# A change to a kernel

A Trainium2 kernel in raw Bass. Each change is traced through the code before it is run; then its result is given, and at the end why.

## The inputs

From the reference program:

~~~python
kernel_name = 'mk_gnn_resnorm_d4_gnn_r64_f66bf6'
~~~

The reference program's inputs, by name, type and shape:

~~~text
x: float32 [100000, 64]
src: int32 [25000]
dst: int32 [25000]
edge_attr_3: float32 [25000, 3]
L0_gnn_Wd1: float32 [3, 64]
L0_gnn_bd1: float32 [64]
L0_gnn_g1: float32 [64]
L0_gnn_b1: float32 [64]
L0_gnn_Wd2: float32 [64, 64]
L0_gnn_bd2: float32 [64]
L0_gnn_g2: float32 [64]
L0_gnn_b2: float32 [64]
L0_gnn_W1: float32 [64, 64]
L0_gnn_W2: float32 [64, 64]
L0_gnn_W3: float32 [64, 64]
L1_gnn_W_l: float32 [64, 64]
L1_gnn_W_r: float32 [64, 64]
L1_gnn_b: float32 [64]
L1_gnn_gamma: float32 [64]
L1_gnn_beta: float32 [64]
L2_gnn_W: float32 [1, 128]
L2_gnn_b: float32 [1]
L3_gnn_W1: float32 [128, 64]
L3_gnn_b1: float32 [128]
L3_gnn_W2: float32 [128, 128]
L3_gnn_b2: float32 [128]
L3_gnn_W3: float32 [64, 128]
L3_gnn_b3: float32 [64]
~~~

## The kernel

This version passes the check below. Parts that the changes do not touch are left out, as marked.

~~~python
import math
import concourse.bass as bass
from concourse import mybir
from contextlib import ExitStack
F32 = mybir.dt.float32
I32 = mybir.dt.int32
BF16 = mybir.dt.bfloat16
F16 = mybir.dt.float16
ALU = mybir.AluOpType
ACT = mybir.ActivationFunctionType
AX = mybir.AxisListType.X
N = 100000
# ... lines 13 to 18 left out
ITERS = -(-E // (2 * CE))
EP = ITERS * 2 * CE
NT = EP // P
# ... lines 22 to 73 left out
def build(nc, a, out):
    ctx = ExitStack()
    with ctx:
# ... lines 77 to 85 left out
        k.lastq = k.sb("lastq", [NT // 2, 2 * P])
# ... lines 87 to 146 left out
def index_stage(nc, k, a):
    Q = NT // 2
    with Stage(nc, "ix") as g:
# ... lines 150 to 156 left out
        crow = g.sb("crow", [1, 3, Q + 1]); carry = g.sb("carry", [Q, 1])
# ... lines 158 to 171 left out
        with nc.Block() as block:
# ... lines 173 to 238 left out
            def _(pe):
# ... lines 240 to 251 left out
                nc.tensor.matmul(pc[:, :], crow[:, 2, 0:Q], k.ones[0:1, 0:1], start=True, stop=True).then_inc(dturned, 1)
# ... lines 253 to 271 left out
            def _(dve):
                v = nc.vector
                dve.wait_ge(ends_in, 96)
                v.tensor_tensor(k.lastq[:, :], ends[:, 0, :], ends[:, 1, :], ALU.not_equal).then_inc(esteps, 1)
# ... lines 276 to 280 left out
                v.tensor_copy(endf[:, 3, :], k.lastq[:, :])
                v.tensor_scalar(endf[:, 1, :], k.lastq[:, :], -float(NONE), float(NONE), ALU.mult,
# ... lines 283 to 291 left out
                v.scalar_tensor_tensor(jump[:, :], endf[:, 0, :], 1.0, k.lastq[:, :], ALU.add, ALU.mult).then_inc(marked, 1)
# ... lines 293 to 308 left out
                v.memset(crow[:, 2, 0:1], 0.0)
# ... lines 310 to 314 left out
                for n in range(2):
                    i = v.tensor_copy(crow[:, n, 0:Q], pr[n][:, :])
                i.then_inc(dsteps, 1)
                dve.wait_ge(dsteps, 2)
                v.tensor_tensor_scan(crow[:, 2, 1:Q + 1], crow[:, 1, 0:Q], crow[:, 0, 0:Q], 0.0, ALU.mult, ALU.add)\
# ... lines 320 to 368 left out
def reuse(eng, sem, value):
    if not (isinstance(value, int) and value == 0):
        eng.wait_ge(sem, value)
# ... lines 372 to 400 left out
def edge_stage(nc, k, a):
    UNITS = 2 * ITERS
    HALF = CE // 2
    with Stage(nc, "mg") as g:
# ... lines 405 to 420 left out
        zero = g.sb("zero", [1, 2 * NT])
# ... lines 422 to 425 left out
        names = ("wide_blank", "wide_in", "ones_in", "attr_in", "blank", "summed_w", "centered_w", "w_turned", "w_flat", "w_inner", "blocks",
                 "inner_in", "product", "prod", "var", "clamped", "ln", "rstd", "scaled0",
                 "first", "gelu1", "second", "added", "sq", "sumsq", "var_ln", "dev", "scaled", "turned", "gelu2",
# ... lines 429 to 432 left out
        with nc.Block() as block:
# ... lines 434 to 466 left out
            def _(pe):
# ... lines 468 to 506 left out
                t.matmul(prn[:, :, :].rearrange("p n a -> p (n a)"), zero[:, 0:P], zero[:, :], start=True, stop=False,
# ... lines 508 to 513 left out
                for c in range(QUARTER + 1):
                    if c < QUARTER:
                        reuse(pe, e["prod"], max(0, c - 1))
                        t.matmul(pD[c % 2][0:100, :], inner[:, :], attr[0:100, c * CE:c * CE + CE], start=True, stop=True)\
                            .then_inc(e["product"], 1)
# ... lines 519 to 537 left out
                for j in range(ITERS):
                    for hf in range(2):
                        m = 2 * j + hf
                        pe.wait_ge(e["scaled"], m + 1)
# ... lines 542 to 603 left out
            def _(dve):
# ... lines 605 to 628 left out
                def sums(j):
                    for hf in range(2):
                        m = 2 * j + hf
                        dve.wait_ge(e["sq"], m + 1)
                        v.tensor_reduce(out=q[:, m * CT:(m + 1) * CT], in_=groups(zq[hf][:, :], CT), op=ALU.add,
                                        axis=AX).then_inc(e["sumsq"], 1)
# ... lines 635 to 641 left out
                v.memset(zero[:, :], 0.0).then_inc(e["zero_in"], 1)
# ... lines 643 to 657 left out
                for c in range(QUARTER + 2):
                    if c < QUARTER:
                        dve.wait_ge(e["product"], c + 1)
# ... lines 661 to 667 left out
                for j in range(ITERS):
# ... lines 669 to 673 left out
                    if j:
                        sums(j - 1)
                    equal(j)
                sums(ITERS - 1)
                dve.wait_ge(e["dev"], 1)
                def scale(j):
                    for hf in range(2):
                        m = 2 * j + hf
                        reuse(dve, e["turned"], max(0, m - 1))
                        v.tensor_tensor(groups(zn[hf][:, :], CT), groups(k.z[:, m * HALF:(m + 1) * HALF], CT),
                                        over(q[:, m * CT:(m + 1) * CT], C), ALU.mult).then_inc(e["scaled"], 1)
# ... lines 685 to 705 left out
class NodeLane:
# ... lines 707 to 718 left out
    def parts(self, i, b):
        return D_REST if isinstance(i, int) and self.first + i == NODE_PAIRS - 1 and b == 1 else P
# ... lines 721 to 725 left out
    def sp_load(self, sp, i, w):
        for b in range(2):
            p = self.parts(i, b)
            if not isinstance(i, int) or i >= 2:
# ... lines 730 to 786 left out
    def dve_norm(self, dve, i, w):
        d = self.d
        for b in range(2):
            p = self.parts(i, b)
            dve.wait_ge(d["dev"], last_of(i, b))
            if not isinstance(i, int) or i >= 1:
# ... lines 793 to 814 left out
    def act_flat(self, act, i, b):
        d = self.d
        if self.parts(i, b) == P:
            act.wait_ge(d["turned"], last_of(i, b))
            if not isinstance(i, int) or i >= 1:
                act.wait_ge(self.turned_out[b], 16 * i)
            self.nc.scalar.activation(self.ZT[b][:, :], self.pXT[:, :], ACT.Copy).then_inc(d["flat"], 1)
def attention_stage(nc, k, a):
    with Stage(nc, "at") as g:
# ... lines 824 to 837 left out
        Q = pairs("Q", [P, 2 * CT * C])
# ... lines 839 to 845 left out
        zero = g.sb("zero", [1, 2 * (P + 1)])
# ... lines 847 to 853 left out
        e = {n: g.sem(n) for n in ("starts", "turned", "ends", "anew", "products", "maxed", "diffs", "weights", "decay", "weighed", "summed", "back",
                                   "shifted", "ratio", "added", "sum", "cen", "sq", "sumsq", "ln", "dev", "norm", "masked",
                                   "gram", "lnsum", "sums", "zsum", "zcen", "zsq", "zsumsq", "zln", "zdev", "znorm")}
# ... lines 857 to 859 left out
        with nc.Block() as block:
            @block.gpsimd
            def _(pool):
                bound = pool.to_reg(N - 1)
                def gather(q, w, more=True):
                    for b in range(2):
# ... lines 866 to 868 left out
                        if b == 0 and more:
# ... lines 870 to 875 left out
                with pool.Fori(0, ITERS // 2 - 1) as j:
                    gather(2 * j + 2, 0)
                    gather(2 * j + 3, 1)
                gather(ITERS - 1, 0, more=False)
            @block.sync
            def _(sp):
# ... lines 882 to 890 left out
                def step(q, r, w, more=True):
                    if q is not None and more:
                        lane.sp_load(sp, q + 1, 1 - w)
                    if r is not None:
                        lane.sp_store(sp, r)
                    edges(q, r)
                    if r is not None:
                        lane.sp_store_turned(sp, r)
# ... lines 899 to 902 left out
                with sp.Fori(0, ITERS // 2 - 2) as j:
# ... lines 904 to 906 left out
                step(ITERS - 1, ITERS - 2, 0, more=False)
# ... lines 908 to 913 left out
            def _(pe):
# ... lines 915 to 960 left out
                t.matmul(pG[:, :, :].rearrange("p n f -> p (n f)"), zero[:, 0:P], zero[:, :], start=True, stop=False,
# ... lines 962 to 965 left out
            def _(act):
                s = nc.scalar
                s.preload_act_table_set(LN_EXP)
                def step(q, r, w):
# ... lines 970 to 995 left out
                    for b in second:
                        act.wait_ge(e["lnsum"], last_of(r, b))
                        s.activation(D[b][:, :], D[b][:, :], ACT.Exp, scale=-1.0).then_inc(e["sums"], 1)
# ... lines 999 to 1020 left out
                by_step(act, step)
            @block.vector
            def _(dve):
# ... lines 1024 to 1035 left out
                v.memset(zero[:, :], 0.0).then_inc(e["starts"], 1)
# ... lines 1037 to 1039 left out
                def step(q, r, w):
# ... lines 1041 to 1081 left out
                    for b in second:
                        dve.wait_ge(e["sums"], last_of(r, b))
# ... lines 1084 to 1118 left out
                by_step(dve, step)
# ... lines 1120 to 1134 left out
def by_step(eng, step):
    assert ITERS % 2 == 1
    step(0, None, 0)
    step(1, 0, 1)
    step(2, 1, 0)
    with eng.Fori(0, ITERS // 2 - 1) as j:
        step(2 * j + 3, 2 * j + 2, 1)
        step(2 * j + 4, 2 * j + 3, 0)
    step(None, ITERS - 1, 1)
# ... lines 1144 to 1149 left out
def by_ring(eng, step):
# ... lines 1151 to 1153 left out
    with eng.Fori(0, ITERS // 2 - 1) as j:
        step(2 * j + 3, 1)
        step(2 * j + 4, 0)
def by_two(eng, step):
    step(0, 0)
    step(1, 1)
    with eng.Fori(0, ITERS // 2 - 1) as j:
# ... lines 1161 to 1163 left out
def again(q):
    return not isinstance(q, int) or q >= 2
def stage_columns(nc, cols, w, columns, staged, q):
    nc.gpsimd.tensor_copy(cols[w][:, :], columns[:, bass.ds(2 * CT * q, 2 * CT)]).then_inc(staged, 1)
def gather_rows(nc, pool, cols, passed, table, slot, turned, got, bound, q, w, b):
    if not isinstance(q, int) or q >= 2:
# ... lines 1170 to 1176 left out
def gather_loop(nc, pool, k, cols, staged, passed, table, slot, turned, got, bound):
    def step(q, w, more=True):
        pool.wait_ge(staged, q + 1)
        gather_rows(nc, pool, cols, passed, table, slot, turned, got, bound, q, w, 0)
        if more:
            if not isinstance(q, int) or q >= 1:
                for b in range(2):
                    pool.wait_ge(got[1 - w][b], ring_count(q - 1, 1 - w, 16 * CT))
            stage_columns(nc, cols, 1 - w, k.pos, staged, q + 1)
        gather_rows(nc, pool, cols, passed, table, slot, turned, got, bound, q, w, 1)
# ... lines 1187 to 1189 left out
    with pool.Fori(0, ITERS // 2 - 2) as j:
# ... lines 1191 to 1193 left out
    step(ITERS - 1, 0, more=False)
def dense_rows(ap, c):
    first = N - DN if isinstance(c, int) and c == D_FULL else c * DN
# ... lines 1197 to 1199 left out
class DenseLane:
    def __init__(self, nc, g, k, n):
# ... lines 1202 to 1218 left out
        self.e = {m: g.sem(f"{m}{n}") for m in (
            "turned", "flat", "product", "relu", "sq", "sums", "clamped", "ln", "inv", "upright", "scaled", "mixed2",
            "sq2", "sumsq2", "ln2", "dev2", "norm2", "turned3", "flat3", "first", "hid", "second", "deep", "third", "zflat", "zback",
            "max", "less", "exp", "esum", "erec", "soft", "mixed4", "sq4", "sumsq4", "ln4", "dev4", "norm4")}
    def sp_load(self, sp, i, w, c):
        if not isinstance(i, int) or i >= 2:
            sp.wait_ge(self.e["mixed2"], i - 1)
        sp.dma_start(self.X[w][:, :], dense_rows(self.k.x1, c)).then_inc(self.x_in[w], 16)
        if not isinstance(c, int) or c < D_FULL:
# ... lines 1228 to 1231 left out
    def pe_turn(self, pe, i, w):
        t, e = self.nc.tensor, self.e
        pe.wait_ge(self.x_in[w], 8 * i + (8 if w else 16))
        reuse(pe, e["scaled"], i)
# ... lines 1236 to 1238 left out
    def act_flat(self, act, i, w):
        e = self.e
        act.wait_ge(e["turned"], 1)
        reuse(act, e["product"], i)
        self.nc.scalar.activation(self.XF[w][:, :], self.pY[:, :], ACT.Copy).then_inc(e["flat"], 1)
    def pe_product(self, pe, i, w, c):
        e = self.e
        if isinstance(c, int) and c == D_FULL:
            pe.wait_ge(e["flat"], 1)
        else:
            pe.wait_ge(self.xf_in[w], 8 * i + (8 if w else 16))
            reuse(pe, e["scaled"], i)
        self.nc.tensor.matmul(self.pY[:, :], self.k.wbn_r[:, :], self.XF[w][:, :], start=True, stop=True)\
            .then_inc(e["product"], 1)
    def act_relu(self, act, i):
        e = self.e
        act.wait_ge(e["product"], i + 1)
        reuse(act, e["upright"], i)
        self.nc.scalar.activation(self.U[:, :], self.pY[:, :], ACT.Relu, bias=self.k.col[:, 7:8]).then_inc(e["relu"], 1)
    def act_square(self, act, i):
        e = self.e
        act.wait_ge(e["relu"], i + 1)
        reuse(act, e["sums"], i)
        self.nc.scalar.activation(self.Q[:, :], self.U[:, :], ACT.Square).then_inc(e["sq"], 1)
    def pe_sums(self, pe, i):
# ... lines 1264 to 1268 left out
        s.then_inc(e["sums"], 1)
    def dve_clamp(self, dve, i):
        e = self.e
        dve.wait_ge(e["sums"], i + 1)
# ... lines 1273 to 1275 left out
    def pe_upright(self, pe, i):
# ... lines 1277 to 1281 left out
        s.then_inc(e["upright"], 1)
    def act_log(self, act, i):
        e, st, s = self.e, self.st, self.nc.scalar
        act.wait_ge(e["clamped"], i + 1)
        reuse(act, e["scaled"], i)
# ... lines 1287 to 1291 left out
    def dve_scale(self, dve, i):
        e, G = self.e, NODE_ROWS
        dve.wait_ge(e["upright"], i + 1)
        dve.wait_ge(e["inv"], i + 1)
        self.nc.vector.tensor_tensor(groups(self.T[:, :], G), groups(self.pY[:, :], G), over(self.st[:, 1, :], C),
                                     ALU.mult).then_inc(e["scaled"], 1)
    def dve_mix2(self, dve, i, w):
        e = self.e
        dve.wait_ge(e["scaled"], i + 1)
        reuse(dve, e["sq2"], i)
        self.nc.vector.tensor_tensor(self.Y[:, :], self.T[:, :], self.X[w][:, :], ALU.add).then_inc(e["mixed2"], 1)
    def act_square2(self, act, i):
        e = self.e
        act.wait_ge(e["mixed2"], i + 1)
        reuse(act, e["sumsq2"], i)
        self.nc.scalar.activation(self.R[:, :], self.Y[:, :], ACT.Square).then_inc(e["sq2"], 1)
    def dve_sumsq2(self, dve, i):
# ... lines 1309 to 1311 left out
        self.nc.vector.tensor_reduce(out=self.st[:, 2, :], in_=groups(self.R[:, :], NODE_ROWS), op=ALU.add, axis=AX)\
            .then_inc(e["sumsq2"], 1)
    def act_log2(self, act, i):
        e, st, s = self.e, self.st, self.nc.scalar
        act.wait_ge(e["sumsq2"], i + 1)
# ... lines 1317 to 1323 left out
    def dve_norm2(self, dve, i, w):
        e, G = self.e, NODE_ROWS
        dve.wait_ge(e["dev2"], i + 1)
        if not isinstance(i, int) or i >= 2:
# ... lines 1328 to 1445 left out
class LaneOrder:
# ... lines 1447 to 1450 left out
    def run(self, eng, step):
# ... lines 1452 to 1454 left out
        with eng.Fori(0, (last - 2) // 2) as j:
# ... lines 1456 to 1459 left out
    def run_queue(self, sp, step):
# ... lines 1461 to 1463 left out
        with sp.Fori(0, even // 2 - 1) as j:
# ... lines 1465 to 1468 left out
    def load(self, sp, i, w):
        if not isinstance(i, int) or i < self.count:
            self.lane.sp_load(sp, i, w, i + self.first)
    def store(self, sp, i, out):
        if not isinstance(i, int) or 0 <= i < self.count:
# ... lines 1474 to 1476 left out
def override_rows(nc, pool, k, table, width, idx, landing, sems, trips, bound):
    gp = nc.gpsimd
    with pool.Fori(0, trips) as j:
# ... lines 1480 to 1492 left out
def mean_stage(nc, k, a):
    with Stage(nc, "me") as g:
# ... lines 1495 to 1503 left out
        zero = g.sb("zero", [1, 2 * (P + 1)])
# ... lines 1505 to 1513 left out
        def by_node_step(eng, step):
# ... lines 1515 to 1517 left out
            with eng.Fori(0, ITERS // 2 - 3) as j:
# ... lines 1519 to 1522 left out
        def beside(q):
            return not isinstance(q, int) or q < count
        with nc.Block() as block:
# ... lines 1526 to 1531 left out
            def _(sp):
# ... lines 1533 to 1537 left out
                def step(q, r, w):
                    if not isinstance(q, int) or q + 1 < count:
                        lane.sp_load(sp, q + 1, 1 - w)
                    if r is not None:
                        lane.sp_store(sp, r)
                    for b in range(2):
                        sp.wait_ge(e["mean"], last_of(q, b))
                        sp.dma_start(one(by_chunk(k.agg), 2 * q + b), ends(X[w][b])[:, :, 1, :])\
                            .then_inc(agg_out[w][b], 16)
                    if not isinstance(q, int) or q + 2 < ITERS:
                        own_rows(q + 2, w)
                    if r is not None:
                        lane.sp_store_turned(sp, r)
# ... lines 1551 to 1559 left out
            def _(pe):
# ... lines 1561 to 1563 left out
                t.matmul(pG[:, :, :].rearrange("p n f -> p (n f)"), zero[:, 0:P], zero[:, :], start=True, stop=False,
# ... lines 1565 to 1596 left out
                def step(q, r, w):
                    if beside(q):
                        lane.act_square(act, q, w)
                    if r is not None:
                        lane.act_flat(act, r, 0)
                        lane.act_flat(act, r, 1)
                    if beside(q):
                        lane.act_dev(act, q)
                by_node_step(act, step)
            @block.vector
            def _(dve):
# ... lines 1608 to 1611 left out
                v.memset(zero[:, :], 0.0).then_inc(e["starts"], 1)
# ... lines 1613 to 1661 left out
        mean, ex2, var, scale, shift = (r[:, n, :] for n in range(5))
# ... lines 1663 to 1717 left out
def update_stage(nc, k):
    Q2 = NT // 2
    G = 2 * CT
    with Stage(nc, "up") as g:
# ... lines 1722 to 1727 left out
        Q = pairs("Q", [P, G * C])
# ... lines 1729 to 1736 left out
        more = g.sb("more", [Q2, 2 * P]); cum = g.sb("cum", [Q2, 2 * P])
        zero = g.sb("zero", [Q2, 2 * P])
        crow = g.sb("crow", [1, 4, Q2 + 1])
# ... lines 1740 to 1743 left out
        pT = g.ps("pT", [Q2, 1])
        x_in = [g.pair(f"x_in{w}_") for w in range(2)]
        x2_out = g.pair("x2_out"); s3_out = g.pair("s3_out")
        names = ("turned", "flat", "product", "relu", "sq", "sums", "clamped", "ln", "inv", "upright", "scaled", "mixed",
                 "sq2", "sumsq2", "ln2", "dev2", "ln3", "dev3", "norm2", "norm3", "weighed", "dot", "passed", "tail_pe",
                 "tail", "ready")
        e = {n: g.sem(n) for n in names}
        with nc.Block() as block:
            @block.sync
            def _(sp):
# ... lines 1754 to 1761 left out
                def store(q):
                    for b in range(2):
# ... lines 1764 to 1767 left out
                        sp.wait_ge(e["norm3"], last_of(q, b))
                        sp.dma_start(one(by_chunk(k.t3), 2 * q + (b + 2 * ITERS)), groups(S3[b][:, :], CT)).then_inc(s3_out[b], 16)
                for q in range(2):
                    load(q, q, used=False)
                with sp.Fori(0, ITERS // 2 - 1) as j:
                    for w in range(2):
                        load(2 * j + (w + 2), w)
                        store(2 * j + w)
                load(ITERS - 1, 0)
                for q in range(ITERS - 3, ITERS):
                    store(q)
                for b in range(2):
                    sp.wait_ge(x2_out[b], 32 * ITERS)
                    sp.wait_ge(s3_out[b], 16 * ITERS)
            @block.tensor
            def _(pe):
                t = nc.tensor
                def turn(q, w, b):
                    pe.wait_ge(x_in[w][b], ring_uses(q, w, 48))
                    reuse(pe, e["flat"], 2 * q)
                    for n in range(CT):
                        t.transpose(pX[b][:, n * P:n * P + P], X[w][b][:, n * P:n * P + P], k.ident[:, :])
                    for n in range(CT // 2):
                        i = t.transpose(pX[b][:, (CT + n) * P:(CT + n) * P + P], R[w][b][:, n * P:n * P + P],
                                        k.ident[:, :])
# ... lines 1793 to 1799 stand in the diff
                                 start=True, stop=True)
                    t.matmul(pU[b][:, 2 * P:4 * P], k.wbn_r[:, :], XF[b][:, CE:CE + 2 * P], start=True, stop=True)\
                        .then_inc(e["product"], 1)
                def sums(q, b):
                    pe.wait_ge(e["sq"], last_of(q, b))
                    for n in range(CT):
                        i = t.matmul(pU[b][:, 2 * n:2 * n + 2], Q[b][:, n * P:n * P + P], k.halves[:, :],
                                     start=True, stop=True)
                    i.then_inc(e["sums"], 1)
                def upright(q, b):
                    pe.wait_ge(e["clamped"], last_of(q, b))
                    for n in range(CT):
# ... lines 1812 to 1827 stand in the diff
                                    dot[:, :].rearrange("p (q h) -> p h q", h=2)[:, h, :], k.ident[:, :])
                i.then_inc(e["tail_pe"], 1)
                pe.wait_ge(e["tail"], 5)
                t.matmul(pU[0][0:1, 0:Q2], dq[:, 0:1], k.ident[0:Q2, 0:Q2], start=True, stop=True)
                t.matmul(pU[1][0:1, 0:Q2], cum[:, 0:1], k.ident[0:Q2, 0:Q2], start=True, stop=True)\
                    .then_inc(e["tail_pe"], 1)
                pe.wait_ge(e["tail"], 8)
                t.matmul(pT[:, :], crow[:, 2, 1:Q2 + 1], k.ones[0:1, 0:1], start=True, stop=True)\
                    .then_inc(e["tail_pe"], 1)
            @block.scalar
            def _(act):
                s = nc.scalar
                s.preload_act_table_set(LN_EXP)
                def flat(q, b):
                    act.wait_ge(e["turned"], last_of(q, b))
                    reuse(act, e["product"], 2 * q)
                    s.activation(XF[b][:, :], pX[b][:, 0:6 * P], ACT.Copy).then_inc(e["flat"], 1)
                def relu(q, b):
                    act.wait_ge(e["product"], last_of(q, b))
                    reuse(act, e["upright"], 2 * q)
                    s.activation(U[b][:, :], pU[b][:, :], ACT.Relu, bias=k.col[:, 7:8]).then_inc(e["relu"], 1)
                def square(q, b):
                    act.wait_ge(e["relu"], last_of(q, b))
                    reuse(act, e["sums"], 2 * q)
                    s.activation(Q[b][:, :], U[b][:, :], ACT.Square).then_inc(e["sq"], 1)
                def inverse(q, b):
                    act.wait_ge(e["clamped"], last_of(q, b))
                    reuse(act, e["scaled"], 2 * q)
# ... lines 1856 to 1859 left out
                def square2(r, b):
                    act.wait_ge(e["mixed"], last_of(r, b))
                    reuse(act, e["sumsq2"], 2 * r)
                    s.activation(QY[b][:, :], Y[b][:, :], ACT.Square).then_inc(e["sq2"], 1)
                def dev(r, b):
                    act.wait_ge(e["sumsq2"], last_of(r, b))
                    reuse(act, e["norm2"], 2 * r)
                    reuse(act, e["norm3"], 2 * r)
# ... lines 1868 to 1875 left out
                def step(q, r, w):
                    if q is not None:
                        flat(q, 0)
                        flat(q, 1)
                    if r is not None:
                        square2(r, 0)
                    if q is not None:
                        relu(q, 0)
                        square(q, 0)
                    if r is not None:
                        square2(r, 1)
                    if q is not None:
                        relu(q, 1)
                        square(q, 1)
                    if r is not None:
                        dev(r, 0)
                    if q is not None:
                        inverse(q, 0)
                    if r is not None:
                        dev(r, 1)
                    if q is not None:
                        inverse(q, 1)
                by_step(act, step)
            @block.vector
            def _(dve):
                v = nc.vector
                def clamp(q, b):
                    dve.wait_ge(e["sums"], last_of(q, b))
                    reuse(dve, e["ln"], 2 * q)
                    v.tensor_scalar(st[b][:, 0, :], pU[b][:, 0:G], 1e-24, None, ALU.max).then_inc(e["clamped"], 1)
                def scale(q, b):
                    dve.wait_ge(e["upright"], last_of(q, b))
                    dve.wait_ge(e["inv"], last_of(q, b))
                    reuse(dve, e["mixed"], 2 * q)
                    v.tensor_tensor(groups(T[b][:, :], G), groups(pU[b][:, :], G), over(st[b][:, 1, :], C), ALU.mult)\
                        .then_inc(e["scaled"], 1)
# ... lines 1912 to 1917 stand in the diff
                def sumsq2(r, b):
                    dve.wait_ge(e["sq2"], last_of(r, b))
                    reuse(dve, e["ln3"], 2 * r)
                    v.tensor_reduce(out=st[b][:, 2, :], in_=groups(QY[b][:, :], G), op=ALU.add, axis=AX)\
                        .then_inc(e["sumsq2"], 1)
                def norm(r, b):
                    dve.wait_ge(e["dev2"], last_of(r, b))
                    reuse(dve, x2_out[b], 32 * r)
                    v.tensor_tensor(groups(X2[b][:, :], G), groups(Y[b][:, :], G), over(st[b][:, 3, :], C), ALU.mult)\
                        .then_inc(e["norm2"], 1)
                    dve.wait_ge(e["dev3"], last_of(r, b))
                    reuse(dve, s3_out[b], 16 * r)
                    v.tensor_tensor(groups(S3[b][:, :], CT), groups(Y[b][:, CT * C:], CT), over(sc[b][:, :], C), ALU.mult)\
                        .then_inc(e["norm3"], 1)
                def weigh(r, b):
                    dve.wait_ge(e["norm2"], last_of(r, b))
                    v.tensor_tensor(groups(WT[b][:, :], CT), groups(X2[b][:, 0:CT * C], CT),
                                    k.w_att_d[:, :].unsqueeze(1).to_broadcast([P, CT, C]), ALU.mult)\
                        .then_inc(e["weighed"], 1)
                def dots(r, b):
                    dve.wait_ge(e["weighed"], last_of(r, b))
                    dve.sem_inc(e["passed"], 1)
                    v.tensor_reduce(out=dot[:, bass.ds((2 * r + b) * CT, CT)], in_=groups(WT[b][:, :], CT),
                                    op=ALU.add, axis=AX).then_inc(e["dot"], 1)
# ... lines 1942 to 1971 stand in the diff
                v.tensor_tensor(dq[:, :], pX[0][0:Q2, 0:2 * P], k.lastq[:, :], ALU.mult).then_inc(e["tail"], 2)
                dve.wait_ge(e["tail"], 3)
                v.tensor_tensor_scan(left(cum[:, :]), left(more[:, :]), left(zero[:, :]), 1.0, ALU.mult, ALU.add)\
                    .then_inc(e["tail"], 1)
                v.tensor_tensor_scan(left(dq[:, :]), left(more[:, :]), left(dq[:, :]), 0.0, ALU.mult, ALU.add)\
                    .then_inc(e["tail"], 1)
                dve.wait_ge(e["tail_pe"], 2)
                v.tensor_copy(crow[:, 0, 0:Q2], pU[0][0:1, 0:Q2])
                v.tensor_copy(crow[:, 1, 0:Q2], pU[1][0:1, 0:Q2]).then_inc(e["tail"], 1)
                dve.wait_ge(e["tail"], 6)
                v.tensor_tensor_scan(left(crow[:, 2, 0:Q2]), left(crow[:, 1, 0:Q2]), left(crow[:, 0, 0:Q2]), 0.0,
                                     ALU.mult, ALU.add).then_inc(e["tail"], 1)
                dve.wait_ge(e["tail"], 7)
                v.tensor_scalar(dq[:, :], dq[:, :], k.b_att[0:Q2, 0:1], None, ALU.add).then_inc(e["tail"], 1)
                dve.wait_ge(e["tail"], 8)
                dve.wait_ge(e["tail_pe"], 3)
                v.tensor_copy(more[:, 0:1], pT[:, :]).then_inc(e["tail"], 1)
                dve.wait_ge(e["tail"], 9)
                v.scalar_tensor_tensor(dq[:, :], cum[:, :], more[:, 0:1], dq[:, :], ALU.mult, ALU.add)\
                    .then_inc(e["ready"], 1)
def attention2_stage(nc, k):
    Q2 = NT // 2
    G = 2 * CT
    with Stage(nc, "a2") as g:
# ... lines 1996 to 2005 left out
        more, ahead, behind, cumf, cumb, pre_f, pre_b, zero, lg, mf, mb, top, ex, sf, sb_, al = (
            g.sb(n, [Q2, 2 * P]) for n in ("more", "ahead", "behind", "cumf", "cumb", "pre_f", "pre_b", "zero",
                                           "lg", "mf", "mb", "top", "ex", "sf", "sb", "al"))
        row_ = {n: g.sb("row_" + n, [1, Q2 + 1]) for n in ("allf", "allb", "addf", "addb", "endf", "endb", "maxf", "maxb",
                                                          "sumf", "sumb")}
        cc = g.sb("cc", [Q2, 4])
        pQ = g.ps("pQ", [Q2, 2 * P])
        pr = [g.ps(f"pr{n}", [1, Q2]) for n in range(2)]
        pc = g.ps("pc", [Q2, 2])
# ... lines 2015 to 2017 left out
        e = {n: g.sem(n) for n in ("starts", "steps", "weighed", "pe_mid", "exped", "alpha", "scaled", "turned",
                                   "summed", "back", "sq", "sumsq", "ln", "dev", "norm", "over")}
        left = lambda ap: ap[:, ::-1]
        with nc.Block() as block:
            @block.sync
            def _(sp):
# ... lines 2024 to 2034 left out
                with sp.Fori(0, ITERS // 2 - 1) as j:
# ... lines 2036 to 2045 left out
            def _(pe):
                t = nc.tensor
                pe.wait_ge(e["starts"], 8)
                t.matmul(pr[0][:, :], cumf[:, 2 * P - 1:2 * P], k.ident[0:Q2, 0:Q2], start=True, stop=True)
                t.matmul(pr[1][:, :], cumb[:, 0:1], k.ident[0:Q2, 0:Q2], start=True, stop=True).then_inc(e["pe_mid"], 1)
# ... lines 2051 to 2054 left out
                for base, ends_, rows_in in ((4, (mf, mb), ("maxf", "maxb")), (13, (sf, sb_), ("sumf", "sumb"))):
                    pe.wait_ge(e["steps"], base)
                    t.matmul(pr[0][:, :], ends_[0][:, 2 * P - 1:2 * P], k.ident[0:Q2, 0:Q2], start=True, stop=True)
                    t.matmul(pr[1][:, :], ends_[1][:, 0:1], k.ident[0:Q2, 0:Q2], start=True, stop=True)\
                        .then_inc(e["pe_mid"], 1)
                    pe.wait_ge(e["steps"], base + 4)
                    t.matmul(pc[:, 0:1], row_[rows_in[0]][:, 0:Q2], k.ones[0:1, 0:1], start=True, stop=True)
                    t.matmul(pc[:, 1:2], row_[rows_in[1]][:, 1:Q2 + 1], k.ones[0:1, 0:1], start=True, stop=True)\
                        .then_inc(e["pe_mid"], 1)
                pe.wait_ge(e["alpha"], 1)
                for h in range(2):
                    i = t.transpose(pA[0][:, h * Q2:h * Q2 + Q2], al[:, h * P:h * P + P], k.ident[0:Q2, 0:Q2])
                i.then_inc(e["pe_mid"], 1)
                def turn(q, w):
                    pe.wait_ge(e["scaled"], q + 1)
                    for b in range(2):
                        if not isinstance(q, int) or q >= 1:
                            pe.wait_ge(e["summed"], 2 * q + (b - 1))
                        for n in range(CT):
                            m = (b * CT + n) * C
                            i = t.matmul(pA[b][0:C, n * P:n * P + P], WS[w][:, m:m + C], k.ident[:, :],
                                         start=True, stop=True)
                        i.then_inc(e["turned"], 1)
                def back(q, w):
                    pe.wait_ge(own_in[w], ring_uses(q, w, 16))
                    if not isinstance(q, int) or q >= 2:
# ... lines 2081 to 2090 left out
                def step(q, r, w):
                    if q is not None:
                        turn(q, w)
                        back(q, w)
                pe.wait_ge(e["alpha"], 2)
                by_step(pe, step)
            @block.scalar
            def _(act):
# ... lines 2099 to 2102 left out
                def step(q, r, w):
                    if q is None:
                        return
                    act.wait_ge(e["back"], q + 1)
                    reuse(act, e["sumsq"], q)
                    s.activation(QY[:, :], pB[w][:, :], ACT.Square).then_inc(e["sq"], 1)
                    act.wait_ge(e["sumsq"], q + 1)
                    reuse(act, e["over"], q)
                    s.activation(st[:, 1, :], st[:, 0, :], ACT.Ln, scale=1.0 / C, bias=k.eps[:, 0:1]).then_inc(e["ln"], 1)
                    act.wait_ge(e["ln"], q + 1)
                    s.activation(st[:, 1, :], st[:, 1, :], ACT.Exp, scale=-0.5).then_inc(e["dev"], 1)
                by_step(act, step)
            @block.vector
            def _(dve):
                v = nc.vector
                v.memset(zero[:, :], 0.0).then_inc(e["starts"], 1)
                v.tensor_scalar(more[:, :], k.lastq[:, :], -1.0, 1.0, ALU.mult, ALU.add).then_inc(e["starts"], 1)
                v.tensor_scalar(ahead[:, :], k.sameq[:, :], BIG, -BIG, ALU.mult, ALU.add).then_inc(e["starts"], 1)
                v.tensor_scalar(behind[:, :], k.lastq[:, :], -BIG, None, ALU.mult).then_inc(e["starts"], 1)
                dve.wait_ge(e["starts"], 4)
                v.tensor_tensor_scan(cumf[:, :], k.sameq[:, :], zero[:, :], 1.0, ALU.mult, ALU.add).then_inc(e["starts"], 1)
                v.tensor_tensor_scan(left(cumb[:, :]), left(more[:, :]), left(zero[:, :]), 1.0, ALU.mult, ALU.add)\
                    .then_inc(e["starts"], 1)
                for n, x in (("maxf", 0), ("maxb", Q2)):
                    v.memset(row_[n][:, x:x + 1], -BIG)
                for n, x in (("sumf", 0), ("sumb", Q2)):
# ... lines 2129 to 2134 left out
                v.tensor_copy(row_["allf"][:, 0:Q2], pr[0][:, :]).then_inc(e["starts"], 1)
                v.tensor_copy(row_["allb"][:, 0:Q2], pr[1][:, :]).then_inc(e["starts"], 1)
                dve.wait_ge(e["starts"], 10)
                v.tensor_scalar(row_["addf"][:, 0:Q2], row_["allf"][:, 0:Q2], BIG, -BIG, ALU.mult, ALU.add)
                v.tensor_scalar(row_["addb"][:, 0:Q2], row_["allb"][:, 0:Q2], BIG, -BIG, ALU.mult, ALU.add)\
# ... lines 2140 to 2149 left out
                def carries(seen, n, maskf, maskb, rowf, rowb, start, op0, op1):
                    dve.wait_ge(e["pe_mid"], seen)
                    v.tensor_copy(row_["endf"][:, 0:Q2], pr[0][:, :]).then_inc(e["steps"], 1)
                    v.tensor_copy(row_["endb"][:, 0:Q2], pr[1][:, :]).then_inc(e["steps"], 1)
                    dve.wait_ge(e["steps"], n + 2)
                    v.tensor_tensor_scan(row_[rowf][:, 1:Q2 + 1], row_[maskf][:, 0:Q2], row_["endf"][:, 0:Q2], start,
                                         op0, op1).then_inc(e["steps"], 1)
                    v.tensor_tensor_scan(left(row_[rowb][:, 0:Q2]), left(row_[maskb][:, 0:Q2]),
                                         left(row_["endb"][:, 0:Q2]), start, op0, op1).then_inc(e["steps"], 1)
# ... lines 2159 to 2172 left out
                v.tensor_tensor_scan(left(sb_[:, :]), left(more[:, :]), left(ex[:, :]), 0.0, ALU.mult, ALU.add)\
# ... lines 2174 to 2194 left out
                def scale(q, w):
                    if not isinstance(q, int) or q >= 2:
                        dve.wait_ge(e["turned"], 2 * q - 2)
                    v.tensor_tensor(groups(WS[w][:, :], G), groups(rows[:, bass.ds(q * (G * C), G * C)], G),
                                    over(alpha[:, bass.ds(q * G, G)], C), ALU.mult).then_inc(e["scaled"], 1)
# ... lines 2200 to 2205 left out
                def step(q, r, w):
                    if q is not None:
                        scale(q, w)
                    if r is not None:
                        dve.wait_ge(e["sq"], r + 1)
                        reuse(dve, e["ln"], r)
                        v.tensor_reduce(out=st[:, 0, :], in_=groups(QY[:, :], G), op=ALU.add, axis=AX)\
                            .then_inc(e["sumsq"], 1)
                    if q is not None:
                        total(q, 0)
                    if r is not None:
                        dve.wait_ge(e["dev"], r + 1)
                        if not isinstance(r, int) or r >= 2:
                            dve.wait_ge(x3_out[1 - w], ring_uses(r, 1 - w, 16) - 16)
                        v.tensor_tensor(groups(X3[1 - w][:, :], G), groups(pB[1 - w][:, :], G), over(st[:, 1, :], C),
                                        ALU.mult).then_inc(e["norm"], 1)
                    if q is not None:
                        total(q, 1)
                    if r is not None:
                        dve.wait_ge(e["norm"], r + 1)
                        if not isinstance(r, int) or r >= 2:
                            dve.wait_ge(d3_out[1 - w], ring_uses(r, 1 - w, 16) - 16)
                        v.tensor_tensor(groups(D3[1 - w][:, :], G), groups(X3[1 - w][:, :], G),
                                        over(k.dinv[:, bass.ds(r * G, G)], C), ALU.mult).then_inc(e["over"], 1)
                by_step(dve, step)
def gcn1_stage(nc, k, out):
    with Stage(nc, "g1") as g:
# ... lines 2233 to 2247 left out
        with nc.Block() as block:
# ... lines 2249 to 2254 left out
            def _(sp):
# ... lines 2256 to 2274 left out
                def step(q, w):
                    more = not isinstance(q, int) or q + 2 < ITERS
                    if more:
                        load(q + 2, w)
                    beside.load(sp, q + 2, w)
                    if more:
                        row_in(q + 2, w)
                    store(q)
                    beside.store(sp, q - 2, out)
# ... lines 2284 to 2293 left out
            def _(pe):
                t = nc.tensor
                b1 = k.parts[:, 0:H]
                def turn(q, w, b):
                    pe.wait_ge(got[w][b], ring_count(q, w, 16 * CT))
                    pe.wait_ge(own_in[w][b], ring_count(q, w, 32))
                    reuse(pe, e["flat"], 2 * q)
                    for n in range(CT):
                        i = t.transpose(pA[b][:, n * P:n * P + P], W[w][b][:, n * P:n * P + P], k.ident[:, :])
                    i.then_inc(e["turned"], 1)
# ... lines 2304 to 2322 left out
                def step(q, w, x, y, z):
                    turn(q, w, 0)
                    if x is not None:
                        lane.pe_product(pe, x, w, None)
                    turn(q, w, 1)
                    source(q, w, 0)
                    if y is not None:
                        lane.pe_turn3(pe, y, 1 - w)
                    if x is not None:
                        lane.pe_sums(pe, x)
                    if y is not None:
                        lane.pe_first(pe, y)
                    source(q, w, 1)
                    if x is not None:
                        lane.pe_upright(pe, x)
                    if y is not None:
                        lane.pe_second(pe, y)
                    target(q, w, 0)
                    if y is not None:
                        lane.pe_third(pe, y)
                    target(q, w, 1)
                    if y is not None:
                        lane.pe_zback(pe, y)
# ... lines 2346 to 2443 left out
def gcn2_stage(nc, k, out):
    with Stage(nc, "g2") as g:
# ... lines 2446 to 2465 left out
        with nc.Block() as block:
# ... lines 2467 to 2472 left out
            def _(sp):
# ... lines 2474 to 2489 left out
                def step(q, w):
                    more = not isinstance(q, int) or q + 2 < ITERS
                    if more:
                        own_rows(q + 2, w)
                    beside.load(sp, q + 2, w)
                    store(q)
                    beside.store(sp, q - 2, out)
# ... lines 2497 to 2640 left out
                def scale(q, b):
                    dve.wait_ge(e["third_d"], last_of(q, b))
                    reuse(dve, zd_out[b], 16 * q)
                    v.tensor_tensor(groups(Z[b][:, 0:CT * C], CT), groups(pD[b][:, 0:CT * C], CT),
                                    over(k.dinv2[:, bass.ds((2 * q + b) * CT, CT)], C), ALU.mult)\
                        .then_inc(e["z_d"], 1)
# ... lines 2647 to 2675 left out
def output_stage(nc, k, out):
    with Stage(nc, "ou") as g:
# ... lines 2678 to 2685 left out
        Q = pairs("Q", [P, CT * C])
# ... lines 2687 to 2697 left out
        e = {n: g.sem(n) for n in ("starts", "turned", "flat", "summed", "totals", "kept", "max", "less", "scaled", "exp",
                                   "esum", "erec", "soft", "mixed", "sq", "sumsq", "ln", "dev", "norm")}
        with nc.Block() as block:
            @block.gpsimd
            def _(pool):
                in_tables, in_out = pool.to_reg(2 * EP - 1), pool.to_reg(N - 1)
                def scatter(q, w):
                    pool.wait_ge(sent, q + 1)
                    for b in range(2):
# ... lines 2707 to 2714 left out
                        if b == 0 and not (isinstance(q, int) and q == ITERS - 1):
                            if not isinstance(q, int) or q >= 1:
# ... lines 2717 to 2724 left out
                with pool.Fori(0, ITERS // 2 - 1) as j:
# ... lines 2726 to 2733 left out
            def _(sp):
# ... lines 2735 to 2752 left out
                def step(q, w):
                    more = not isinstance(q, int) or q + 2 < ITERS
                    if more:
                        load(q + 2, w)
                    beside.load(sp, q + 2, w)
                    if more:
                        row_in(q + 2, w)
                    beside.store(sp, q - 2, out)
# ... lines 2761 to 2767 left out
                with sp.Fori(0, ITERS // 2 - 1) as j:
# ... lines 2769 to 2772 left out
            def _(pe):
# ... lines 2774 to 2776 left out
                def turn(q, w, b):
                    pe.wait_ge(got[w][b], ring_count(q, w, 16 * CT))
                    pe.wait_ge(own_in[w][b], ring_count(q, w, 32))
                    reuse(pe, e["summed"], 2 * q)
                    reuse(pe, e["flat"], 2 * q)
                    for n in range(CT):
                        i = t.transpose(pA[b][:, n * P:n * P + P], W[w][b][:, n * P:n * P + P], k.ident[:, :])
                    i.then_inc(e["turned"], 1)
# ... lines 2785 to 2795 left out
                def step(q, w, x, y, z):
                    if x is not None:
                        lane.pe_product(pe, x, w, None)
                    turn(q, w, 0)
                    turn(q, w, 1)
                    if y is not None:
                        lane.pe_turn3(pe, y, 1 - w)
                    if x is not None:
                        lane.pe_sums(pe, x)
                    if y is not None:
                        lane.pe_first(pe, y)
                    if x is not None:
                        lane.pe_upright(pe, x)
                    if y is not None:
                        lane.pe_second(pe, y)
                    total(q, w, 0)
                    if y is not None:
                        lane.pe_third(pe, y)
                    total(q, w, 1)
                    if y is not None:
                        lane.pe_zback(pe, y)
                beside.run(pe, step)
            @block.scalar
            def _(act):
# ... lines 2820 to 2862 left out
                def finish(q, w):
                    for b in range(2):
                        act.wait_ge(e["scaled"], last_of(q, b))
# ... lines 2866 to 2879 left out
            def _(dve):
# ... lines 2881 to 2920 left out
                def finish(q, w):
# ... lines 2922 to 2929 left out
                    for b in range(2):
                        dve.wait_ge(e["less"], last_of(q, b))
                        v.tensor_tensor(O4(b), O4(b), over(k.dinv[:, bass.ds((2 * q + b) * CT, CT)], C),
                                        ALU.mult).then_inc(e["scaled"], 1)
# ... lines 2934 to 2959 left out
def dense_stage(nc, k, out):
    G = NODE_ROWS
    with Stage(nc, "de") as g:
# ... lines 2963 to 2970 left out
        def run(eng, step):
# ... lines 2972 to 2974 left out
            with eng.Fori(0, pairs // 2 - 2) as j:
# ... lines 2976 to 2981 left out
        with nc.Block() as block:
            @block.gpsimd
            def _(pool):
# ... lines 2985 to 2989 left out
                def gather(q, w, h):
                    if not isinstance(q, int) or q >= 1:
                        pool.wait_ge(kept[h], q)
                    pool.sem_inc(passed, 1)
                    for t in range(CT):
# ... lines 2995 to 2998 left out
                        if t == 1:
                            if h == 1:
                                keep(q, 0)
                            elif not isinstance(q, int) or q >= 1:
                                keep(q - 1, 1)
                def step(q, w):
                    pool.wait_ge(staged, q + 1)
                    gather(q, w, 0)
                    if not isinstance(q, int) or q < ITERS - 1:
                        stage_columns(nc, cols, 1 - w, k.pos, staged, q + 1)
                    gather(q, w, 1)
                stage_columns(nc, cols, 0, k.pos, staged, 0)
                step(0, 0)
                with pool.Fori(0, ITERS // 2 - 1) as j:
# ... lines 3013 to 3018 left out
            def _(sp):
# ... lines 3020 to 3022 left out
                def store(i):
                    a.sp_store(sp, i, 2 * i + BLOCKS_BESIDE, out)
                    if isinstance(i, int) and i == pairs - 1:
# ... lines 3026 to 3029 left out
                with sp.Fori(0, pairs // 2 - 2) as j:
# ... lines 3031 to 3040 left out
            def _(pe):
                def step(q, r, s, w):
                    if q is not None:
                        if isinstance(q, int) and q == pairs - 1:
# ... lines 3045 to 3070 left out
            def _(act):
                nc.scalar.preload_act_table_set(LN_EXP)
                def step(q, r, s, w):
                    if isinstance(q, int) and q == pairs - 1:
# ... lines 3075 to 3129 left out
            def _(dve):
# ... lines 3131 to 3169 left out
                def dots(q):
                    for h in range(2):
                        dve.wait_ge(kept[h], q + 1)
                    if not isinstance(q, int) or q >= 1:
# ... lines 3174 to 3186 left out
                with dve.Fori(0, trips) as j:
# ... lines 3188 to 3223 left out
~~~

## The check

Each version is built for the chip and then run in the instruction-level simulator with its race detector on. The run must end, and the outputs must be finite and agree with the reference within bounds. A version can fail by a data race, a semaphore race, a deadlock, NaN or inf, wrong values, a read of memory that it has not written, or a refusal by the build. The simulator fills memory that was never written with NaN and refuses most reads of bytes that still belong to an earlier tile.

## Change 1, to the kernel above

~~~diff
--- before.py
+++ after.py
@@ -1793,7 +1793,8 @@
                     i.then_inc(e["turned"], 1)
                 def product(q, b):
                     pe.wait_ge(e["flat"], last_of(q, b))
-                    reuse(pe, e["scaled"], 2 * q)
+                    if not isinstance(q, int) or q >= 1:
+                        pe.wait_ge(e["scaled"], 2 * q + (b - 1))
                     own = XF[b][:, 0:CE].rearrange("p (j h e) -> p h j e", h=2, e=P)
                     for h in range(2):
                         t.matmul(groups(pU[b][C * h:C * h + C, 0:2 * P], 2), k.wbn[:, :], own[:, h, :, :],
@@ -1812,16 +1813,24 @@
                         i = t.matmul(pU[b][:, n * P:n * P + P], U[b][:, n * P:n * P + P], k.center[:, :],
                                      start=True, stop=True)
                     i.then_inc(e["upright"], 1)
-                def step(q, r, w):
-                    if q is not None:
-                        turn(q, w, 0)
-                        turn(q, w, 1)
-                        product(q, 0)
-                        product(q, 1)
-                        for b in range(2):
-                            sums(q, b)
-                            upright(q, b)
-                by_step(pe, step)
+                def step(q, w, more=True):
+                    product(q, 0)
+                    product(q, 1)
+                    if more:
+                        turn(q + 1, 1 - w, 0)
+                        turn(q + 1, 1 - w, 1)
+                    for b in range(2):
+                        sums(q, b)
+                    for b in range(2):
+                        upright(q, b)
+                turn(0, 0, 0)
+                turn(0, 0, 1)
+                step(0, 0)
+                step(1, 1)
+                with pe.Fori(0, ITERS // 2 - 1) as j:
+                    step(2 * j + 2, 0)
+                    step(2 * j + 3, 1)
+                step(ITERS - 1, 0, more=False)
                 pe.wait_ge(e["dot"], 2 * ITERS)
                 for h in range(2):
                     i = t.transpose(pX[0][0:Q2, h * P:h * P + P],
@@ -1912,6 +1921,8 @@
                 def mix(q, w, b):
                     dve.wait_ge(e["scaled"], last_of(q, b))
                     reuse(dve, e["sq2"], 2 * q)
+                    if not isinstance(q, int) or q >= 1:
+                        dve.wait_ge(e["norm3"], 2 * q + (b - 1))
                     v.tensor_tensor(groups(Y[b][:, 0:CT * C], CT), groups(T[b][:, 0:CT * C], CT),
                                     ends(X[w][b])[:, :, 0, :], ALU.add)
                     v.tensor_tensor(Y[b][:, CT * C:], T[b][:, CT * C:], R[w][b][:, :], ALU.add).then_inc(e["mixed"], 1)
@@ -1942,30 +1953,25 @@
                 def step(q, r, w):
                     if r is not None:
                         sumsq2(r, 0)
+                        sumsq2(r, 1)
                     if q is not None:
                         clamp(q, 0)
-                    if r is not None:
-                        sumsq2(r, 1)
-                    if q is not None:
                         clamp(q, 1)
                     if r is not None:
                         norm(r, 0)
-                        weigh(r, 0)
                     if q is not None:
                         scale(q, 0)
+                        scale(q, 1)
                         mix(q, w, 0)
                     if r is not None:
                         norm(r, 1)
+                        weigh(r, 0)
+                    if q is not None:
+                        mix(q, w, 1)
+                    if r is not None:
                         weigh(r, 1)
                         dots(r, 0)
-                    if q is not None:
-                        scale(q, 1)
-                        mix(q, w, 1)
-                    if r is not None:
                         dots(r, 1)
-                v.memset(zero[:, :], 0.0)
-                v.memset(crow[:, 2, Q2:Q2 + 1], 0.0)
-                v.tensor_scalar(more[:, :], k.lastq[:, :], -1.0, 1.0, ALU.mult, ALU.add).then_inc(e["tail"], 1)
                 by_step(dve, step)
                 left = lambda ap: ap[:, ::-1]
                 dve.wait_ge(e["tail_pe"], 1)
~~~

### Trace

1. The hunks, in order.
 - Hunk 1: in PE `product(q, b)`, the wait on `scaled` goes from `2 * q` for both halves to `2 * q + (b - 1)` for q >= 1. It touches `pU[b]`.
 - Hunk 2: PE `step` no longer runs through `by_step`. `turn` of the next trip moves behind `product`, and both `sums` precede both `upright`. It touches `pX`, `pU`, `turned`, `product`, `sums` and `upright`.
 - Hunk 3: `mix` gains a wait on `norm3`. It touches `Y[b]`.
 - Hunk 4: DVE `step` is reordered, and three setup lines before `by_step(dve, step)` go: the memset of `zero`, the memset of `crow[:, 2, Q2:Q2 + 1]`, and the `tensor_scalar` into `more` with `.then_inc(e["tail"], 1)`.

2. Hunk 1. Is `pU[b]` free when `product(q, b)` starts? Its last reader is `scale(q - 1, b)`, which increments `scaled`. DVE issues `scale(q,0)` then `scale(q,1)` each step, so the increment of `scale(q-1, b)` brings the count to 2(q-1) + b + 1 = 2q + b - 1. For q = 1: b = 0 waits 1, b = 1 waits 2. For q = 5: 9 and 10. These equal the needed counts. The other readers, `relu` and `clamp`, come earlier in the same chain, because `upright` waits `clamped` and `scale` waits `upright`. While `product(q,0)` writes `pU[0]`, DVE may still read `pU[1]`. `upright` fills CT chunks of P columns and `product` writes up to column 4P, so each half covers 512 fp32, which is a whole 2 KiB bank by the Trainium skill's PSUM page. The two halves are separate tensors and so do not share a bank. Closed.

3. Hunk 2, trips. ITERS is odd (`assert ITERS % 2 == 1`). The order is `turn(0)`, `step(0,0)`, `step(1,1)`, then the loop with `step(2j+2,0)` and `step(2j+3,1)`. The last trip is j = ITERS//2 - 2, which ends at step ITERS-2 and turns ITERS-1 with w = 0. Then comes `step(ITERS - 1, 0, more=False)`. Each q is turned once and multiplied once, and slot `1 - w` has the parity of q + 1.

4. Does the early `turn(q+1)` overwrite `pX` still being read? It waits `flat` >= 2(q+1), which covers both `flat` calls of q. `product(q,1)` has already waited `last_of(q, 1)`, the same number. `flat(q+1, b)` waits `product` >= 2(q+1), so `XF` is not rewritten under `product(q)`. Closed by `reuse(act, e["product"], 2 * q)`.

5. Can the early `turn` close a cycle with the loads? PE step q needs load(q+1). On the sync queue, load(q+1) stands behind `store(q-2)`, which waits `norm3` of q-2. DVE does that in step q-1, with r = q-2. DVE step q-1 needs the uprights of q-1, from PE step q-1. The wait inside `load` is left out. A release of X by `mix(q-1)` would also belong to DVE step q-1. No edge points back to PE step q in the printed lines.

6. Does `sums(q,1)` before `upright(q,0)` block anything? `sums(q,1)` waits `sq` of (q,1). ACT reaches that after `square2(r,1)` and `relu(q,1)`. `square2(r,1)` waits `mixed(r,1)`, done at DVE step r. `relu(q,1)` waits only `product(q,1)` and `upright` >= 2q, from the preceding trip. None of these needs `upright(q,0)`. `sums` waits `sq`, which follows `relu` on ACT, so its overwriting of `pU[b]` is ordered. `upright(q,b)` waits `clamped(q,b)`, so the clamp has read `pU[b]`.

7. Hunk 4's order against ACT, in a middle step q = 4, r = 3. ACT runs `flat`, `square2(3,0)`, `relu`/`square` of (4,0), `square2(3,1)`, `relu`/`square` of (4,1), `dev(3,0)`, `inverse(4,0)`, `dev(3,1)`, `inverse(4,1)`. DVE runs both `sumsq2(3)`, both `clamp(4)`, `norm(3,0)`, both `scale(4)`, `mix(4,0)`, `norm(3,1)`, `weigh(3,0)`, `mix(4,1)`, then `weigh(3,1)` and both `dots`. `scale(4,1)` now stands before `norm(3,1)`. It needs `inverse(4,1)`, behind `dev(3,1)`, whose printed waits are `sumsq2` at 8 and `norm2`, `norm3` at 6; both norms of r = 2 are done. So no cycle appears.

8. Hunk 3: is `Y[b]` free? `mix(4,0)` waits `norm3` >= 7, which is `norm(3,0)`. `mix(4,1)` waits 8, which is `norm(3,1)`. Both are issued earlier on the same queue, so the counts are reachable and neither wait can hang. `weigh(3,0)` waits `norm2` >= 7, already given by `norm(3,0)`. `dots(3,b)` waits `weighed` at 7 and 8, both preceding on the queue. Closed.

9. Now the three removed lines. The old hunk spans lines 1942 to 1971, so the `tensor_scalar` printed at 1968 is the removed one. The hunk offsets are +9 before `mix` and +11 at `step`, which the printed additions and deletions explain, so no line is moved elsewhere. The question is what the loss does to `tail`.

10. The `tail` count in the original: `more` 1; `dq` multiply +2 makes 3, and DVE waits 3; the two scans make 5, and PE waits 5; the `crow` copies make 6, waited as 6; the row scan makes 7, waited as 7; the bias add makes 8, waited as 8; the `more` copy makes 9, waited as 9. The printed increments account for every wait exactly, with the removed line as the first unit.

11. The same walk after the change. After the trips, PE waits `dot` >= 2 * ITERS; `dots` gives one per half, so that is met, and `tail_pe` becomes 1. DVE passes `dve.wait_ge(e["tail_pe"], 1)`. The multiply into `dq` increments by 2, so `tail` stands at 2. Next is `dve.wait_ge(e["tail"], 3)`. Every later `tail` increment is on DVE behind this wait. PE issues nothing towards `tail`; it waits at `pe.wait_ge(e["tail"], 5)`. The value stays 2 for ever. An unseen increment elsewhere would have made the original waits loose, which the exact count in step 10 speaks against.

12. The other consequence is that `more`, `zero` and the last element of `crow` row 2 have no writer before the scans. Their first reads, `left(more[:, :])` and `left(zero[:, :])`, stand behind the wait for 3, so the unwritten read is not reached before the stall.

13. Weighing: the reordered loop closes on its printed counts, hunks 1 and 3 exactly. The missing `tail` increment stops DVE at the wait for 3 and PE at the wait for 5 on every schedule. The unwritten `more` and `zero` would be the second fault, shielded by that wait. The forecast is a hang in the tail of the update stage.

Verdict before the run: it deadlocks (chance of passing: 2 in 100).

### Result

The version deadlocked.

~~~text
DeadlockException: Deadlock detected!
simulate(): machine quiescent with 23 timeline(s) still parked — deadlock:
  Core 0: DVE waits for an instruction of its own.
  The program has branches, so an instruction said to be still to come may never run.
  Core 0: DVE is stuck at I-9350 (TensorScalarPtr, kernel.py:1980): up_tail (Sem132) is 2 
~~~

## Trying a fix

Step 11 found it. `up_tail (Sem132) is 2` is its count; kernel.py:1980 (I-9350, TensorScalarPtr) is the first `tensor_tensor_scan`, by hunk 4's line count, behind `dve.wait_ge(e["tail"], 3)`. The message is cut there. The three removed lines are due back, writes included.

~~~diff
--- before.py
+++ after.py
@@ -1973,4 +1973,7 @@
                         dots(r, 0)
                         dots(r, 1)
+                v.memset(zero[:, :], 0.0)
+                v.memset(crow[:, 2, Q2:Q2 + 1], 0.0)
+                v.tensor_scalar(more[:, :], k.lastq[:, :], -1.0, 1.0, ALU.mult, ALU.add).then_inc(e["tail"], 1)
                 by_step(dve, step)
                 left = lambda ap: ap[:, ::-1]
~~~

The `tensor_scalar` gives `tail` its first unit, so the `dq` multiply brings it to 3 and the later waits for 5 to 9 are met. `more`, `zero` and the end of `crow` row 2 are written before their reads. No tile or semaphore is added. The run reached the tail, so the reordered trips end; wrong values or a race in a left-out line, hidden by the stall, remain a small risk. Chance of passing: 94 in 100.

The patched version passed the check.

The pass confirms that restoring the three setup lines suffices, and that no second fault showed behind the stall in the simulator. It cures the fault, adds no order beyond the original setup, and gives up none of the reordering, since these lines run once before the trips. No run tested the two memsets or any hunk alone.

## Why change 1 failed

The rule is semaphore arithmetic from the code: a wait must be reachable from the increments that can come before it. Before the change the `tensor_scalar` ahead of `by_step(dve, step)` gave the first unit and wrote `more`, and the memsets beside it wrote the other operands. A chip would be harmed too: the Trainium skill's page on debugging hangs names an unsatisfiable set of semaphore waits as a cause of hangs. No chip run is shown.

The trace in hindsight. The forecast before the first run was right, and steps 10 and 11 decided it. Step 12 names only the reads of `more` and `zero`: the `crow` element is read by PE's matmul of `crow[:, 2, 1:Q2 + 1]`, behind `pe.wait_ge(e["tail"], 8)`, which is not reached either. Step 5 left the wait inside `load` open because its lines are not printed; the patched version keeps the reordered PE loop and ends, which settles that doubt for the simulator. The same run bears out the closings of steps 2, 7 and 8 for the change as a whole. The unwritten `more`, `zero` and `crow` element of step 12 were shielded by the wait, so that fault was never reached in a run; the patched version does not have it, since the restored lines write all three.

To carry over. When a reordering diff deletes setup lines beside a moved block, recount every later wait on any semaphore those lines increment, and look for the first reads of the buffers they wrote.
